# A change to a kernel

A Trainium2 kernel in raw Bass. Each change is traced through the code before it is run; then its result is given, and at the end why.

## The inputs

The reference program's inputs, by name, type and shape:

~~~text
x: float32 [32, 128, 128]
cond_1024: float32 [32, 128]
L0_cond_W: float32 [128, 256]
L0_cond_b: float32 [128]
L0_cond_alpha: float32 [128]
L0_attn_Wq: float32 [128, 128]
L0_attn_bq: float32 [128]
L0_attn_Wk: float32 [128, 128]
L0_attn_bk: float32 [128]
L0_attn_Wv: float32 [128, 128]
L0_attn_bv: float32 [128]
L0_attn_Wo: float32 [128, 128]
L0_attn_bo: float32 [128]
L0_attn_rel_k_emb: float32 [257, 8]
L0_attn_rel_v_emb: float32 [257, 8]
L0_cond2_Wx: float32 [128, 128]
L0_cond2_Wh: float32 [128, 128]
L0_cond2_b: float32 [128]
L0_ffn_router_w: float32 [8, 128]
L0_ffn_expert_w1: float32 [8, 512, 128]
L0_ffn_expert_b1: float32 [8, 512]
L0_ffn_expert_w2: float32 [8, 128, 512]
L0_ffn_expert_b2: float32 [8, 128]
~~~

## The kernel

This version passes the check below. Parts that the changes do not touch are left out, as marked.

~~~python
from contextlib import ExitStack
import concourse.bass as bass
from concourse import mybir
F32 = mybir.dt.float32
BF16 = mybir.dt.bfloat16
F16 = mybir.dt.float16
U32 = mybir.dt.uint32
I32 = mybir.dt.int32
ALU = mybir.AluOpType
ACT = mybir.ActivationFunctionType
AX = mybir.AxisListType
P = 128
B = 32
T = 128
D = 128
H = 16
DH = D // H
QUAD = 4
NHG = H // QUAD
BANK = 512
E = 8
FF = 512
FC = FF // P
TC = BANK // B
NCH = T // TC
JT = BANK // P
GB = 8
# ... lines 28 to 33 left out
MT = NT + 1
REL = 2 * T - 1
NP = 3
KS = NP * NP * DH
def build(nc, a):
    with ExitStack() as ctx:
        def sb(name, shape, dt=F32):
            return ctx.enter_context(nc.sbuf_tensor(name, shape, dt))
        def sem(name):
            return ctx.enter_context(nc.semaphore(name))
        s2_dram = nc.dram_tensor("s2_scratch", (H * B, T, T), F32).ap()
        w2_dram = nc.dram_tensor("w2_scratch", (T * DH, H * B), F32).ap()
        qtb_dram = nc.dram_tensor("qtb_scratch", (NCH, NP, DH * H, BANK), BF16).ap()
# ... lines 47 to 50 left out
        xT = sb("xT", [P, T, B])
        wz, wh = sb("wz", [P, D]), sb("wh", [P, D])
        wq, wk, wv, wo = (sb(n, [P, D]) for n in ("wq", "wk", "wv", "wo"))
        wx2, wh2 = sb("wx2", [P, D]), sb("wh2", [P, D])
        cols = sb("cols", [P, 6])
        bv_bc = sb("bv_bc", [P, D])
        leak = sb("leak", [P, 1])
        hs = sb("hs", [P, T, B])
        OT1 = hs[:].rearrange("p t b -> p (t b)").rearrange("p (b t) -> p b t", t=T)
        att = ctx.enter_context(ExitStack())
        def sba(name, shape, dt=F32):
            return att.enter_context(nc.sbuf_tensor(name, shape, dt))
        VW = NP * (DH + 1)
        V27 = sba("V27", [P, B, H, NP, DH + 1], BF16)
        relv27 = sba("relv27", [P, T, NP, DH + 1], BF16)
# ... lines 66 to 73 stand in the diff
        relkS = sbs("relkS", [KS, REL], BF16)
        relv = sbs("relv", [P, T, DH])
        qf = sbs("qf", [P, B, TC])
        kf = sbs("kf", [P, B, TC])
        qp = [sbs(f"qp{i}", [P, NP, BANK], BF16) for i in range(2)]
        qfull = sbs("qfull", [P, NP, B, T], BF16)
        kfull = sbs("kfull", [P, NP, B, T], BF16)
        QS2 = [sbs(f"QS2_{i}", [KS, H, BANK], BF16) for i in range(2)]
        SETS = TC // 4
# ... lines 83 to 91 stand in the diff
        s_rkw = sem("relative_key_parts_written")
        s_rks = sem("relative_key_stack_loaded")
        s_att_in = sem("attention_weights_loaded")
# ... lines 95 to 103 stand in the diff
        s_kps = sem("key_sums_ready")
        s_qf = sem("queries_copied")
        s_kf = sem("keys_copied")
        s_pc = sem("parts_chain")
        s_qp = sem("query_parts_ready")
        s_kp = sem("key_parts_ready")
        s_qw = [sem(f"query_parts_written{i}") for i in range(2)]
        s_qs = [sem(f"query_stack_loaded{i}") for i in range(2)]
        s_s2 = sem("relative_scores_ready")
        s_s2c = sem("relative_scores_copied")
        s_s2w = [sem(f"relative_scores_written{i}") for i in range(SETS)]
        s_full = sem("full_parts_written")
        s_vps = sem("value_sums_ready")
        s_vf = sem("values_copied")
# ... lines 118 to 155 stand in the diff
                for dst, src in ((wq[:], a["wq"]), (wk[:], a["wk"]), (wv[:], a["wv"]), (wo[:], a["wo"]),
                                 (wx2[:], a["wx2"]), (wh2[:], a["wh2"]),
                                 (ident[:], a["ident"]), (bv_bc[:], a["bv"].partition_broadcast(P))):
                    sp.dma_start(dst, src).then_inc(s_att_in, 16)
                sp.wait_ge(s_rkp, 1)
                for n in range(NP):
# ... lines 162 to 364 stand in the diff
                    link(pool.tensor_copy(parts[1], rest))
                    last(pool.tensor_tensor(parts[2], rest, parts[1], ALU.subtract))
                n_rel = [0]
                def rel_link(op):
                    n_rel[0] += 1
                    op.then_inc(s_rel, 1)
                    pool.wait_ge(s_rel, n_rel[0])
                pool.wait_ge(s_rel_in, 32)
                split([rkp[:, n, :] for n in range(NP)], rk, rel_link, lambda op: op.then_inc(s_rkp, 1))
                for t9 in (V27[:].rearrange("p b h n d -> p (b h) n d"), relv27[:]):
                    pool.memset(t9[:, :, 0, DH:], 1.0)
# ... lines 376 to 407 stand in the diff
                return st4.enter_context(nc.sbuf_tensor(name, shape, dt))
            HH = H // 2
            NU = 2 * GB
            RING = 4
            LEAD = 3
            PAIRS = GB // 2
            PSCALE = 1024.0
            PTh = sb4("PTh", [P, P, T], F16)
            PTl = sb4("PTl", [P, P, T], F16)
            pf = [sb4(f"pf{i}", [P, BANK]) for i in range(2)]
            QS = [sb4(f"QS{i}", [KS, H, 2 * T], BF16) for i in range(2)]
            KSt = [sb4(f"KS{i}", [KS, H, 2 * T], BF16) for i in range(2)]
# ... lines 420 to 422 left out
            wsum = [sb4(f"wsum{i}", [P, H, DH + 1]) for i in range(2)]
# ... lines 424 to 453 left out
            with nc.Block() as block:
                @block.sync
                def _(sp):
# ... lines 457 to 465 left out
                    with sp.Fori(0, 2) as gp:
                        with sp.Fori(0, 2) as gm:
                            g = gp * 2 + gm
                            for u in range(NU):
                                if u % 4 == 0:
                                    sp.wait_ge(s_s1, g * NU + (u - 4 + PRIME))
                                    sp.sem_inc(s_spass, 1)
                                    load_stacks(g, u // 4)
                                sp.wait_ge(s_add, g * NU + u + 1)
                                sp.sem_inc(s_spass, 1)
                                half = u % 2
                                src = s2_in[:, bass.ds(gm * GB + u // 2, 1), half * HH:(half + 1) * HH,
# ... lines 478 to 505 left out
                def _(pe):
# ... lines 507 to 509 left out
                    def content_scores(g, u):
                        bl, half = u // 2, u % 2
                        if u % 4 == 0:
                            p = bl // 2
                            pe.wait_ge(s_qks[p % 2], (g * (PAIRS // 2) + p // 2 + 1) * (32 * NP))
                        pe.wait_ge(s_add, g * NU + u - 1 + RING)
                        x = slice(bl % 2 * T, (bl % 2 + 1) * T)
                        for h in range(HH):
                            mm = pe.matmul(ps[2 * (u % 2) + h // 4][:, h % 4 * T:(h % 4 + 1) * T],
                                           QS[bl // 2 % 2][:, half * HH + h, x],
                                           KSt[bl // 2 % 2][:, half * HH + h, x], start=True, stop=True)
                        mm.then_inc(s_s1, 1)
                    def group(g, last):
                        pe.wait_ge(s_w2n, g * NQC + 1)
                        for s in range(NU + 4):
# ... lines 525 to 528 left out
                            if s < NU:
                                pe.wait_ge(s_exp, g * NU + s + 1)
                                for x in range(2):
# ... lines 532 to 535 left out
                                    for j in range(4):
                                        mm = pe.transpose(ps[4 + x][:, j * T:(j + 1) * T],
                                                          sc[s % RING][:, 4 * x + j, :], ident[:])
                                    mm.then_inc(s_tr, 1)
                            if 3 <= s < NU + 2 and s % 2:
# ... lines 541 to 546 left out
                                for h in range(H):
                                    for part in (PTh, PTl):
                                        mm = pe.matmul(ps[6][:, h * VW:(h + 1) * VW], part[:, bl * H + h, :],
# ... lines 550 to 552 left out
                                mm.then_inc(s_w1, 1)
# ... lines 554 to 559 left out
                        for c in range(NQC + 2):
                            if c < NQC:
# ... lines 562 to 571 left out
                                mm.then_inc(s_w2, 1)
# ... lines 573 to 587 left out
                def _(dve):
# ... lines 589 to 592 left out
                    def normalise(s_chain, links, bank, n, summed, rec, out, ready):
                        parts = ps[bank][:, 0:n * VW].rearrange("p (n x d) -> p n d x", x=NP, d=DH + 1)
                        dve.tensor_reduce(summed[:], parts, AX.X, ALU.add).then_inc(s_chain, 1)
                        dve.wait_ge(s_chain, links + 1)
                        dve.reciprocal(rec[:].unsqueeze(2), summed[:, :, DH:]).then_inc(s_chain, 1)
                        dve.wait_ge(s_chain, links + 2)
                        dve.tensor_tensor(out[:], summed[:, :, 0:DH], rec[:].unsqueeze(2).broadcast_to([P, n, DH]),
                                          ALU.mult).then_inc(ready, 1)
                    def scores(g, u):
                        r = u % RING
                        dve.wait_ge(s_s1, g * NU + u + 1 + PRIME)
                        dve.wait_ge(s_s2l[r], (g * (NU // RING) + u // RING + 1) * 16)
                        dve.wait_ge(s_tr, (g * NU + u + 1) * 2)
                        for x in range(2):
                            op = dve.tensor_tensor(sc[r][:, 4 * x:4 * x + 4, :],
                                                   ps[2 * (u % 2) + x][:].rearrange("p (h k) -> p h k", k=T),
                                                   s2t[r][:, 4 * x:4 * x + 4, :], ALU.add)
                        op.then_inc(s_add, 1)
                        dve.wait_ge(s_add, g * NU + u + 1 + RING)
                        dve.tensor_reduce(mx[r][:], sc[r][:], AX.X, ALU.max).then_inc(s_max, 1)
                    def group(g, last):
                        for s in range(NU + 3):
# ... lines 615 to 624 left out
                            if s < NU:
                                rows = slice(s * HH, s * HH + 4)
                                dve.wait_ge(s_pth, (g * NU + s) * 2 + 1)
                                dve.scalar_tensor_tensor(out=PTl[:, rows, :].rearrange("p h q -> p (h q)"),
                                                         in0=ps[4][:], scalar=PSCALE,
                                                         in1=PTh[:, rows, :].rearrange("p h q -> p (h q)"),
                                                         op0=ALU.mult, op1=ALU.subtract).then_inc(s_ptl, 1)
# ... lines 632 to 644 left out
                def _(act):
# ... lines 646 to 650 left out
                    def numerators(g, u):
                        act.wait_ge(s_sub, g * NU + u + 1)
                        act.activation(sc[u % RING][:], sc[u % RING][:], ACT.Exp, scale=DH ** -0.5).then_inc(s_exp, 1)
# ... lines 654 to 748 left out
        mult = sb("mult", [P, MT])
# ... lines 750 to 816 left out
        with nc.Block() as block:
# ... lines 818 to 846 left out
                def step(i, r, scan_on, route_on):
                    m = i * 2 + r
                    o = 1 - r
                    if not scan_on:
                        pe.wait_ge(s_h2, T + 1)
                    if isinstance(m, int) and m == 1:
                        pe.wait_ge(s_rin, 144)
                        pe.wait_ge(s_init, 1)
                    for j in range(TC):
                        if scan_on:
                            t = m * TC + j
                            pe.matmul(ps[j % 2][:, 0:B], wx2[:], xT[:, bass.ds(t, 1), :], start=True, stop=False)
                            pe.wait_ge(s_h2, t + 1)
                            pe.matmul(ps[j % 2][:, 0:B], wh2[:], before(r, j), start=False, stop=True)\
                              .then_inc(s_r, 1)
                        if not route_on:
                            continue
                        c = m - 1
                        if 2 <= j < 2 + JT:
                            k = j - 2
                            if k == 0:
                                pe.wait_ge(s_slot, c + 1)
                            tile = h2[o][:].rearrange("p t b -> p (t b)")[:, k * P:(k + 1) * P]
                            mm = pe.matmul(ps[2][:, k * E:(k + 1) * E], tile, rwT[:], start=True, stop=True)
                            if k == JT - 1:
                                mm.then_inc(s_lg, 1)
                            mm = pe.transpose(ps[3][:, k * P:(k + 1) * P], tile, ident[:])
                            if k == JT - 1:
                                mm.then_inc(s_rt, 1)
                        if j == 10:
                            pe.wait_ge(s_sel, c + 1)
                            chosen = both[:].rearrange("p j e -> p (j e)")
                            pe.matmul(ps[4][:, 0:JT * E], upper[:], chosen, start=True, stop=True)
                            pe.matmul(ps[4][:, JT * E:2 * JT * E], ones[:], chosen, start=True, stop=True)\
                              .then_inc(s_pos, 1)
# ... lines 882 to 887 left out
                def step(i, r, scan_on, route_on):
                    m = i * 2 + r
                    for j in range(TC):
                        if scan_on:
                            t = m * TC + j
                            act.wait_ge(s_r, t + 1)
                            act.activation(h2[r][:, j, :], ps[j % 2][:, 0:B], ACT.Tanh,
                                           bias=cols[:, 5:6]).then_inc(s_h2, 1)
                        if route_on and j == 9:
                            act.wait_ge(s_ea, m)
                            act.activation(ex[:], lg[:], ACT.Exp).then_inc(s_eb, 1)
# ... lines 899 to 906 left out
                def step(i, r, scan_on, route_on):
                    if not route_on:
                        return
                    m = i * 2 + r
                    c = m - 1
                    o = 1 - r
                    pool.wait_ge(s_slot, c + 2)
                    pool.sem_inc(s_rpass, 1)
                    for k in range(2 * JT):
                        pool.indirect_dma_start(xg_dram, bass.IndirectOffsetOnAxis(slotu[o][:, k:k + 1], 0),
                                                rows[o][:, k, :], None).then_inc(s_sc, 16)
                    pool.wait_ge(s_sc, (c + 1) * (16 * 2 * JT))
                    pool.sem_inc(s_scd, 1)
                steps2(pool, step)
            @block.vector
            def _(dve):
# ... lines 923 to 927 left out
                def step(i, r, scan_on, route_on):
# ... lines 929 to 934 left out
                    def link(op):
                        k[0] += 1
                        op.then_inc(s_v, 1)
                        dve.wait_ge(s_v, c * VLINKS + k[0])
# ... lines 939 to 955 left out
                    dve.tensor_tensor(both[:], sel[:, 0], sel[:, 1], ALU.add).then_inc(s_sel, 1)
# ... lines 957 to 981 left out
                    dve.tensor_reduce(slotf[:], exs[:], AX.X, ALU.add).then_inc(s_slotf, 1)
# ... lines 983 to 1011 left out
        xt = [sb(f"xt{i}", [P, P]) for i in range(2)]
# ... lines 1013 to 1037 left out
        with nc.Block() as block:
            @block.sync
            def _(sp):
                def load(i, k, reused):
# ... lines 1042 to 1045 left out
                    sp.dma_start(xr[k][:], xg_dram[bass.ds(first, P), :]).then_inc(s_xr[k], 16)
# ... lines 1047 to 1052 left out
            def _(pe):
                pe.sem_inc(s_up, 2)
                pe.sem_inc(s_dn, 2)
                def turn(i, k, s):
                    pe.wait_ge(s_xr[k % RX], i * 16 + 16)
                    pe.wait_ge(s_xt, s + 1)
                    pe.transpose(ps[k % 2][:, 0:P], xr[k % RX][:, 0:D], ident[:]).then_inc(s_tx, 1)
                def up(k, s):
# ... lines 1061 to 1063 left out
                    for f in range(FC):
                        mm = pe.matmul(ps[2 + k % 2][:, f * P:(f + 1) * P], w1b[k % 2][:, f * P:(f + 1) * P], xt[k % 2][:],
                                       start=True, stop=True)
                    mm.then_inc(s_up, 1)
# ... lines 1068 to 1070 left out
                def step(i, k, s, has_next, has_second):
                    if has_second:
                        turn(i + (k + 2) // RX, k + 2, s + 2)
                    if has_next:
                        up(k + 1, s + 1)
                    pe.wait_ge(s_hid, s + 3)
                    pe.wait_ge(s_w2r, s + 1)
                    pe.wait_ge(s_yr, s + 1)
                    for f in range(FC):
                        mm = pe.matmul(ps[4 + k % 2][:, 0:D], hid[k % 2][:, f, :], w2b[k % 2][:, f * D:(f + 1) * D],
                                       start=(f == 0), stop=(f == FC - 1))
                    mm.then_inc(s_dn, 1)
                over_tiles(pe, step)
            @block.scalar
            def _(act):
                act.sem_inc(s_hid, 2)
                def gelu(k, s):
                    act.wait_ge(s_up, s + 3)
                    act.wait_ge(s_dn, s + 1)
                    for f in range(FC):
                        op = act.activation(hid[k % 2][:, f, :], ps[2 + k % 2][:, f * P:(f + 1) * P], ACT.Gelu,
                                            bias=w1b[k % 2][:, FF + f:FF + f + 1])
                    op.then_inc(s_hid, 1)
                def weights(k, s):
# ... lines 1095 to 1097 left out
                    act.activation(w1b[k % 2][:].unsqueeze(1), w1a[:, bass.ds(e, 1), :], ACT.Copy).then_inc(s_w1, 1)
# ... lines 1099 to 1102 left out
                def step(i, k, s, has_next, has_second):
                    if has_second:
                        weights(k, s + 2)
                    if has_next:
                        gelu(k + 1, s + 1)
# ... lines 1108 to 1110 left out
                def step(i, k, s, has_next, has_second):
                    pool.wait_ge(s_yr, s + 3)
                    pool.sem_inc(s_tpass, 1)
                    pool.indirect_dma_start(yg_dram, bass.IndirectOffsetOnAxis(xr[k][:, D:].bitcast(U32), 0),
                                            yr[k][:], None).then_inc(s_ys[k], 16)
# ... lines 1116 to 1119 left out
            def _(dve):
                dve.sem_inc(s_xt, 2)
                dve.sem_inc(s_yr, 2)
                def columns(k, s):
                    dve.wait_ge(s_tx, s + 1)
                    dve.wait_ge(s_up, s + 1)
                    dve.tensor_copy(xt[k % 2][:], ps[k % 2][:, 0:P]).then_inc(s_xt, 1)
# ... lines 1127 to 1135 left out
                def step(i, k, s, has_next, has_second):
                    if has_second:
                        columns(k, s + 2)
                    if has_next:
                        weights(k + 1, s + 1)
                    dve.wait_ge(s_dn, s + 3)
                    if not (isinstance(i, int) and i == 0):
                        dve.wait_ge(s_ys[k], i * 16)
                    dve.wait_ge(s_w2r, s + 1)
                    dve.tensor_tensor(yr[k][:], ps[4 + k % 2][:, 0:D], w2b[k % 2][:, FC * D:], ALU.add).then_inc(s_yr, 1)
# ... lines 1146 to 1152 left out
        with nc.Block() as block:
# ... lines 1154 to 1183 left out
            def _(act):
                with act.Fori(0, NCH // 2) as i:
                    for r in range(2):
# ... lines 1187 to 1189 left out
                        act.dma_start(a["out"].rearrange("(c j p) d -> c p j d", j=JT, p=P)[bass.ds(c, 1)]
                                      .rearrange("c p j d -> (c p) j d"), x1r[:, bass.ds(c * JT, JT), :])\
                           .then_inc(s_out[r], 16)
                for r in range(2):
                    act.wait_ge(s_out[r], 16 * (NCH // 2))
def kernel(x, cond_1024, L0_cond_W, L0_cond_b, L0_cond_alpha, L0_attn_Wq, L0_attn_bq, L0_attn_Wk, L0_attn_bk,
           L0_attn_Wv, L0_attn_bv, L0_attn_Wo, L0_attn_bo, L0_attn_rel_k_emb, L0_attn_rel_v_emb,
           L0_cond2_Wx, L0_cond2_Wh, L0_cond2_b, L0_ffn_router_w, L0_ffn_expert_w1, L0_ffn_expert_b1,
           L0_ffn_expert_w2, L0_ffn_expert_b2):
    import numpy as np
    import concourse.bacc as bacc
# ... lines 1201 to 1208 stand in the diff
        "wx2": f(L0_cond2_Wx), "wh2": f(L0_cond2_Wh),
        "cols": np.stack([f(v) for v in (L0_cond_b, L0_cond_alpha, f(L0_attn_bq)[dh], f(L0_attn_bk)[dh], L0_attn_bo,
                                         L0_cond2_b)], axis=1),
        "bv": f(L0_attn_bv),
        "relk": f(L0_attn_rel_k_emb)[REL:0:-1].T,
        "relv": f(L0_attn_rel_v_emb)[REL:0:-1],
        "ident": np.eye(P, dtype=np.float32),
        "w1T": f(L0_ffn_expert_w1).transpose(2, 0, 1),
        "w2T": f(L0_ffn_expert_w2).reshape(E, D, FC, P).transpose(3, 0, 2, 1),
# ... lines 1218 to 1220 left out
        "iota": np.arange(E, dtype=np.float32),
        "upper": np.triu(np.ones((P, P), np.float32), 1),
        "ebase": np.arange(E, dtype=np.float32) * CAP,
        "mult": np.arange(MT, dtype=np.float32) * P,
# ... lines 1225 to 1238 left out
~~~

## The check

Each version is built for the chip and then run in the instruction-level simulator with its race detector on. The run must end, and the outputs must be finite and agree with the reference within bounds. A version can fail by a data race, a semaphore race, a deadlock, NaN or inf, wrong values, a read of memory that it has not written, or a refusal by the build. The simulator fills memory that was never written with NaN and refuses most reads of bytes that still belong to an earlier tile.

## Change 1, to the kernel above

~~~diff
--- before.py
+++ after.py
@@ -66,8 +66,8 @@
         scan = ctx.enter_context(ExitStack())
         def sbs(name, shape, dt=F32):
             return scan.enter_context(nc.sbuf_tensor(name, shape, dt))
-        x0 = sbs("x0", [P, TC, B, 2])
-        h1 = [sbs(f"h1_{i}", [P, TC, B]) for i in range(2)]
+        h0 = sbs("h0", [P, B])
+        xz = [sbs(f"xz{i}", [P, TC, B, 2]) for i in range(2)]
         gl = sbs("gl", [P, B, 2])
         pre = sbs("pre", [P, B, 2])
         rkp = sbs("rkp", [DH, NP, REL], BF16)
@@ -83,9 +83,12 @@
         stage = [sbs(f"s2stage{i}", [P, NHG, 4, T]) for i in range(SETS)]
         rk = stage[0][0:DH].rearrange("p g q k -> p (g q k)")[:, 0:REL]
         vf = [relv[:, i * 4 * H:(i + 1) * 4 * H, :] for i in range(2)] \
-            + [x0[:, 0:TC // 2].rearrange("p t b x -> p (t b x)").rearrange("p (h d) -> p h d", d=DH)]
+            + [xz[0][:, 0:TC // 2].rearrange("p t b x -> p (t b x)").rearrange("p (h d) -> p h d", d=DH)]
         ps = [ctx.enter_context(nc.psum_tensor(f"bank{i}", [P, BANK], F32)) for i in range(8)]
         s_scan_in = sem("scan_inputs_loaded")
+        s_x = [sem(f"inputs_loaded{i}") for i in range(3)]
+        s_xz = [sem(f"paired_inputs_loaded{i}") for i in range(2)]
+        s_wzx = sem("input_sums_ready")
         s_rel_in = sem("relative_tables_loaded")
         s_rel = sem("relative_table_chain")
         s_rkp = sem("relative_key_parts_ready")
@@ -95,9 +98,6 @@
         s_leak = sem("leak_ready")
         s_gpre = sem("gate_sums_ready")
         s_gate = sem("gate_ready")
-        s_hs = sem("states_kept")
-        s_leaked = sem("leaked_state_ready")
-        s_x0 = sem("paired_inputs_ready")
         s_pre = sem("tanh_input_ready")
         s_h = sem("state_ready")
         s_qps = sem("query_sums_ready")
@@ -118,38 +118,31 @@
         s_v0 = sem("value_first_parts_ready")
         s_vrest = sem("value_first_parts_subtracted")
         s_v1p = sem("value_second_parts_ready")
-        s_pass = sem("gpsimd_wait_passed")
         s_spass = sem("sync_wait_passed")
         s_vp = sem("value_parts_ready")
         s2_out = s2_dram.rearrange("(g n) q k -> n g q k", g=NHG)
         PLINKS = 7
         QLINKS = 4
-        def start1(r, j):
-            return h1[r][:, j - 1, :] if j else h1[1 - r][:, TC - 1, :]
+        def state(t):
+            return hs[:, t, :] if t >= 0 else h0[:]
         def write_full(eng, dram, full):
             eng.dma_start(dram.rearrange("n p x -> p n x"), full[:].rearrange("p n b t -> p n (b t)")).then_inc(s_full, 16)
         VG = B // 4
         REL_LINKS = 9
         def v_part(g, n):
             return V27[:, 4 * g:4 * g + 4].rearrange("p b h n d -> p (b h) n d")[:, :, n, 0:DH]
-        def macros(eng, step):
-            step(0, 0, True, False, False)
-            step(0, 1, True, True, False)
-            with eng.Fori(1, NCH // 2) as i:
-                for r in range(2):
-                    step(i, r, True, True, True)
-            step(NCH // 2, 0, False, True, True)
-            step(NCH // 2, 1, False, False, True)
+        def relk_window(t):
+            return relkS[:, T - 1 - t:2 * T - 1 - t]
         with nc.Block() as block:
             @block.sync
             def _(sp):
-                for r in range(2):
-                    sp.sem_inc(s_qw[r], 16)
-                for s in range(SETS):
-                    sp.sem_inc(s_s2w[s], 16)
-                for dst, src in ((wz[:], a["wz"]), (wh[:], a["wh"]), (h1[1][:, TC - 1, :], a["condT"]),
-                                 (cols[:], a["cols"]), (xT[:], a["xT"])):
+                for dst, src in ((wz[:], a["wz"]), (wh[:], a["wh"]), (h0[:], a["condT"]), (cols[:], a["cols"])):
                     sp.dma_start(dst, src).then_inc(s_scan_in, 16)
+                for m in range(2):
+                    ts = slice(m * TC, (m + 1) * TC)
+                    sp.dma_start(xT[:, ts, :], a["xT"][:, ts, :]).then_inc(s_x[m], 16)
+                    sp.dma_start(xz[m][:], a["xz"][:, ts]).then_inc(s_xz[m], 16)
+                sp.dma_start(xT[:, 2 * TC:, :], a["xT"][:, 2 * TC:, :]).then_inc(s_x[2], 16)
                 sp.dma_start(rk, a["relk"]).then_inc(s_rel_in, 16)
                 win = bass.AP(a["relv"].tensor, 0, [[DH, P], [1, T * DH]])
                 sp.dma_start(relv[:].rearrange("p q d -> p (q d)"), win).then_inc(s_rel_in, 16)
@@ -162,203 +155,195 @@
                     sp.dma_start(rk_dram[:, n].rearrange("j d x -> d j x"), rkp[:]).then_inc(s_rkw, 16)
                 sp.wait_ge(s_rkw, 16 * NP)
                 sp.dma_start(relkS[:], rk_dram.rearrange("j i d x -> (j i d) x")).then_inc(s_rks, 16)
-                def write_scores(m, s):
-                    c = m - 2
-                    sp.wait_ge(s_s2c, c * TC + 4 * s + 4 + 4)
-                    sp.sem_inc(s_spass, 1)
-                    sp.dma_start(s2_out[:, :, bass.ds(c * TC + 4 * s, 4), :], stage[s][:]).then_inc(s_s2w[s], 16)
-                def step(i, r, scan_on, proj_on, rel_on):
-                    m = i * 2 + r
-                    before = SETS // 2 if scan_on else 0
-                    if rel_on:
-                        for s in range(before):
-                            write_scores(m, s)
-                    if proj_on:
-                        o = 1 - r
-                        fill = i if r else i - 1
-                        sp.wait_ge(s_qp, m + 1)
-                        sp.sem_inc(s_spass, 1)
-                        sp.dma_start(qtb_dram[bass.ds(m - 1, 1)].rearrange("c i p x -> (c p) i x"), qp[o][:])\
-                          .then_inc(s_qw[o], 16)
-                        sp.wait_ge(s_qw[o], fill * 16 + 32)
-                        sp.sem_inc(s_spass, 1)
-                        if rel_on:
-                            sp.wait_ge(s_s2, (m - 2) * TC + 1)
-                        sp.sem_inc(s_spass, 1)
-                        for n in range(NP):
-                            sp.dma_start(QS2[o][n * NP * DH:(n + 1) * NP * DH], qtb_dram[bass.ds(m - 1, 1)].rearrange(
-                                "c i (d h) x -> (c i d) h x", h=H)).then_inc(s_qs[o], 16)
-                    if proj_on and not scan_on:
+                def load_pairs(m):
+                    sp.wait_ge(s_pre, (m - 1) * TC)
+                    sp.dma_start(xz[m % 2][:], a["xz"][:, m * TC:(m + 1) * TC]).then_inc(s_xz[m % 2], 16)
+                def write_scores(c, s):
+                    sp.wait_ge(s_s2c, c * TC + 4 * s + 4)
+                    sp.dma_start(s2_out[:, :, c * TC + 4 * s:c * TC + 4 * s + 4, :], stage[s][:])\
+                      .then_inc(s_s2w[s], 16)
+                def turn_queries(c):
+                    o = c % 2
+                    sp.wait_ge(s_qp, c + 1)
+                    sp.dma_start(qtb_dram[c].rearrange("i p x -> p i x"), qp[o][:]).then_inc(s_qw[o], 16)
+                    sp.wait_ge(s_qw[o], (c // 2) * 16 + 16)
+                    if c >= 2:
+                        sp.wait_ge(s_s2, (c - 1) * TC)
+                    for n in range(NP):
+                        sp.dma_start(QS2[o][n * NP * DH:(n + 1) * NP * DH],
+                                     qtb_dram[c].rearrange("i (d h) x -> (i d) h x", h=H)).then_inc(s_qs[o], 16)
+                for m in range(NCH + 2):
+                    if 2 <= m < NCH:
+                        load_pairs(m)
+                    for s in range(SETS):
+                        if m >= 2:
+                            write_scores(m - 2, s)
+                        if s == (1 if m < NCH else 0) and 1 <= m <= NCH:
+                            turn_queries(m - 1)
+                    if m == NCH:
                         sp.wait_ge(s_pc, PLINKS * (NCH - 1) + QLINKS)
                         write_full(sp, qbt_dram, qfull)
-                    if rel_on:
-                        for s in range(before, SETS):
-                            write_scores(m, s)
-                macros(sp, step)
                 for s in range(SETS):
-                    sp.wait_ge(s_s2w[s], 16 * NCH + 16)
+                    sp.wait_ge(s_s2w[s], 16 * NCH)
             @block.tensor
             def _(pe):
-                pe.sem_inc(s_s2, 1)
-                pe.wait_ge(s_scan_in, 16 * 5)
-                def project(w, bank, r, lo, n):
-                    return pe.matmul(ps[bank][:, lo * B:(lo + n) * B], w[:], h1[1 - r][:, lo:lo + n, :],
+                pe.wait_ge(s_scan_in, 16 * 4)
+                def project(w, bank, m, lo, n):
+                    return pe.matmul(ps[bank][:, lo * B:(lo + n) * B], w[:], hs[:, m * TC + lo:m * TC + lo + n, :],
                                      start=True, stop=True)
-                def step(i, r, scan_on, proj_on, rel_on):
-                    m = i * 2 + r
-                    if proj_on and not rel_on:
-                        pe.wait_ge(s_att_in, 16 * 8)
-                        pe.wait_ge(s_rks, 16)
-                    if proj_on and not scan_on:
-                        pe.wait_ge(s_h, T + 1)
-                        pe.wait_ge(s_qf, m)
-                        project(wq, 2, r, 0, TC).then_inc(s_qps, 1)
-                        pe.wait_ge(s_kf, m)
-                        project(wk, 3, r, 0, TC).then_inc(s_kps, 1)
-                        pe.wait_ge(s_hs, NCH)
-                        for g in range(VG):
-                            if g >= 2:
-                                pe.wait_ge(s_vf, g - 1)
-                            for j in range(4):
-                                mm = pe.matmul(ps[g % 2][:, j * D:(j + 1) * D], hs[:, :, 4 * g + j], wv[:],
-                                               start=True, stop=True)
-                            mm.then_inc(s_vps, 1)
+                def input_sums(m, lo, n):
+                    if lo == 0:
+                        pe.wait_ge(s_x[min(m, 2)], 16)
+                    pe.matmul(ps[m % 2][:, lo * B:(lo + n) * B], wz[:], xT[:, m * TC + lo:m * TC + lo + n, :],
+                              start=(lo == 0), stop=False, skip_group_check=True)
+                def scores(c, j):
+                    t = c * TC + j
+                    if j == 0:
+                        pe.wait_ge(s_qs[c % 2], (c // 2 + 1) * (16 * NP))
+                    if t >= 4:
+                        pe.wait_ge(s_s2c, t - 3)
+                    for g in range(NHG):
+                        mm = pe.matmul(ps[4 + j % 4][:, g * T:(g + 1) * T], QS2[c % 2][:, 4 * g:4 * g + 4, j::TC],
+                                       relk_window(t), start=True, stop=True)
+                    mm.then_inc(s_s2, 1)
+                input_sums(0, 0, TC)
+                for m in range(NCH):
                     for j in range(TC):
-                        if scan_on:
-                            t = m * TC + j
-                            pe.matmul(ps[j % 2][:, 0:B], wz[:], xT[:, bass.ds(t, 1), :], start=True, stop=False)
-                            pe.wait_ge(s_h, t + 1)
-                            pe.matmul(ps[j % 2][:, 0:B], wh[:], start1(r, j), start=False, stop=True)\
-                              .then_inc(s_gpre, 1)
-                            if proj_on and j < 8:
-                                if j == 0:
-                                    pe.wait_ge(s_qf, m)
-                                if j == 4:
-                                    pe.wait_ge(s_kf, m)
-                                mm = project(wk if j >= 4 else wq, 2 + j // 4, r, 4 * (j % 4), 4)
-                                if j % 4 == 3:
-                                    mm.then_inc(s_kps if j >= 4 else s_qps, 1)
-                        if rel_on:
-                            c = m - 2
-                            if j == 0:
-                                pe.wait_ge(s_qs[r], i * (16 * NP))
-                            pe.wait_ge(s_s2c, c * TC + j + 1)
-                            for g in range(NHG):
-                                mm = pe.matmul(ps[4 + j % 4][:, g * T:(g + 1) * T],
-                                               QS2[r][:, 4 * g:4 * g + 4, j::TC],
-                                               relk_window(c, j), start=True, stop=True)
-                            mm.then_inc(s_s2, 1)
-                def relk_window(c, j):
-                    return relkS[:, bass.ds(c * (-TC) + (T - 1 - j), T)]
-                macros(pe, step)
+                        t = m * TC + j
+                        if t:
+                            pe.wait_ge(s_h, t)
+                        pe.matmul(ps[m % 2][:, j * B:(j + 1) * B], wh[:], state(t - 1), start=False, stop=True,
+                                  skip_group_check=True).then_inc(s_gpre, 1)
+                        if m >= 2:
+                            scores(m - 2, j)
+                        if m >= 1 and j < 8:
+                            if m == 1 and j == 0:
+                                pe.wait_ge(s_att_in, 16 * 8)
+                                pe.wait_ge(s_rks, 16)
+                            if m >= 2 and j == 0:
+                                pe.wait_ge(s_qf, 4 * (m - 1))
+                            if m >= 2 and j == 4:
+                                pe.wait_ge(s_kf, 4 * (m - 1))
+                            mm = project(wk if j >= 4 else wq, 2 + j // 4, m - 1, 4 * (j % 4), 4)
+                            if j % 4 == 3:
+                                mm.then_inc(s_kps if j >= 4 else s_qps, 1)
+                        if 8 <= j < 12 and m + 1 < NCH:
+                            input_sums(m + 1, 4 * (j - 8), 4)
+                pe.wait_ge(s_h, T)
+                pe.wait_ge(s_qf, 4 * (NCH - 1))
+                project(wq, 2, NCH - 1, 0, TC).then_inc(s_qps, 1)
+                pe.wait_ge(s_kf, 4 * (NCH - 1))
+                project(wk, 3, NCH - 1, 0, TC).then_inc(s_kps, 1)
+                for g in range(VG):
+                    if g >= 2:
+                        pe.wait_ge(s_vf, g - 1)
+                    for j in range(4):
+                        mm = pe.matmul(ps[g % 2][:, j * D:(j + 1) * D], hs[:, :, 4 * g + j], wv[:],
+                                       start=True, stop=True)
+                    mm.then_inc(s_vps, 1)
+                for c in (NCH - 2, NCH - 1):
+                    for j in range(TC):
+                        scores(c, j)
             @block.scalar
             def _(act):
-                act.sem_inc(s_h, 1)
-                act.sem_inc(s_qf, 1)
-                act.sem_inc(s_kf, 1)
                 act.preload_act_table_set("sigmoid_and_others")
-                act.wait_ge(s_scan_in, 16 * 5)
-                def step(i, r, scan_on, proj_on, rel_on):
-                    m = i * 2 + r
+                act.wait_ge(s_scan_in, 16 * 4)
+                act.wait_ge(s_leak, 1)
+                act.activation(gl[:, :, 1], h0[:], ACT.Copy, scale=leak[:, 0:1])
+                def copy_part(full, bank, bias, lo, n, done):
+                    act.activation(full[:, :, lo:lo + n].rearrange("p b t -> p t b"),
+                                   ps[bank][:, lo * B:(lo + n) * B].rearrange("p (t b) -> p t b", b=B), ACT.Identity,
+                                   bias=cols[:, bias:bias + 1]).then_inc(done, 1)
+                for m in range(NCH):
                     for j in range(TC):
-                        if scan_on:
-                            t = m * TC + j
-                            act.wait_ge(s_gpre, t + 1)
-                            act.activation(gl[:, :, 0], ps[j % 2][:, 0:B], ACT.Sigmoid, bias=cols[:, 0:1]).then_inc(s_gate, 1)
-                            act.wait_ge(s_pre, t + 1)
-                            act.activation(h1[r][:, j, :], pre[:, :, 1], ACT.Tanh)\
-                               .then_inc(s_h, 1)
-                        if proj_on and j == 4:
-                            act.wait_ge(s_qps, m)
-                            act.wait_ge(s_qp, m)
-                            act.activation(qf[:].rearrange("p b t -> p t b"), ps[2][:].rearrange("p (t b) -> p t b", b=B), ACT.Identity,
-                                           bias=cols[:, 2:3]).then_inc(s_qf, 1)
-                        if proj_on and j == 8:
-                            act.wait_ge(s_kps, m)
-                            act.wait_ge(s_kp, m)
-                            act.activation(kf[:].rearrange("p b t -> p t b"),
-                                           ps[3][:].rearrange("p (t b) -> p t b", b=B), ACT.Identity,
-                                           bias=cols[:, 3:4]).then_inc(s_kf, 1)
-                    if proj_on and not scan_on:
-                        act.wait_ge(s_rel, REL_LINKS)
-                        for s in range(VG + 1):
-                            if s < VG:
-                                act.wait_ge(s_vf, s + 1)
-                                act.activation(v_part(s, 0), vf[s % 3], ACT.Copy).then_inc(s_v0, 1)
-                            if s >= 1:
-                                act.wait_ge(s_vrest, s)
-                                act.activation(v_part(s - 1, 1), vf[(s - 1) % 3], ACT.Copy).then_inc(s_v1p, 1)
-                macros(act, step)
-                act.wait_ge(s_kp, NCH + 1)
+                        t = m * TC + j
+                        act.wait_ge(s_gpre, t + 1)
+                        act.activation(gl[:, :, 0], ps[m % 2][:, j * B:(j + 1) * B], ACT.Sigmoid, bias=cols[:, 0:1])\
+                           .then_inc(s_gate, 1)
+                        act.wait_ge(s_pre, t + 1)
+                        act.activation(hs[:, t, :], pre[:, :, 1], ACT.Tanh).then_inc(s_h, 1)
+                        if t + 1 < T:
+                            act.wait_ge(s_h, t + 1)
+                            act.activation(gl[:, :, 1], hs[:, t, :], ACT.Copy, scale=leak[:, 0:1])
+                        if m >= 1 and 4 <= j < 8:
+                            if j == 4:
+                                act.wait_ge(s_qps, m)
+                                if m >= 2:
+                                    act.wait_ge(s_qp, m - 1)
+                            copy_part(qf, 2, 2, 4 * (j - 4), 4, s_qf)
+                        if m >= 1 and 8 <= j < 12:
+                            if j == 8:
+                                act.wait_ge(s_kps, m)
+                                if m >= 2:
+                                    act.wait_ge(s_kp, m - 1)
+                            copy_part(kf, 3, 3, 4 * (j - 8), 4, s_kf)
+                act.wait_ge(s_qps, NCH)
+                act.wait_ge(s_qp, NCH - 1)
+                copy_part(qf, 2, 2, 0, TC, s_qf)
+                act.wait_ge(s_kps, NCH)
+                act.wait_ge(s_kp, NCH - 1)
+                copy_part(kf, 3, 3, 0, TC, s_kf)
+                act.wait_ge(s_rel, REL_LINKS)
+                for s in range(VG + 1):
+                    if s < VG:
+                        act.wait_ge(s_vf, s + 1)
+                        act.activation(v_part(s, 0), vf[s % 3], ACT.Copy).then_inc(s_v0, 1)
+                    if s >= 1:
+                        act.wait_ge(s_vrest, s)
+                        act.activation(v_part(s - 1, 1), vf[(s - 1) % 3], ACT.Copy).then_inc(s_v1p, 1)
+                act.wait_ge(s_kp, NCH)
                 act.wait_ge(s_pc, PLINKS * NCH)
                 write_full(act, kbt_dram, kfull)
                 act.wait_ge(s_full, 32)
             @block.vector
             def _(dve):
-                dve.sem_inc(s_s2c, 4)
-                dve.wait_ge(s_scan_in, 16 * 5)
+                dve.wait_ge(s_scan_in, 16 * 4)
                 dve.tensor_scalar(leak[:], cols[:, 1:2], -1.0, 1.0, ALU.mult, ALU.add).then_inc(s_leak, 1)
-                dve.wait_ge(s_leak, 1)
-                dve.memset(x0[:, :, :, 0], 0.0)
-                def keep(m, r):
-                    dve.tensor_scalar(hs[:, bass.ds((m - 1) * TC, TC), :], h1[1 - r][:], 1.0, None, ALU.mult)\
-                        .then_inc(s_hs, 1)
-                def step(i, r, scan_on, proj_on, rel_on):
-                    m = i * 2 + r
-                    if isinstance(m, int) and m == 1:
-                        dve.wait_ge(s_rkp, 1)
-                    if proj_on and not scan_on:
-                        dve.wait_ge(s_h, T + 1)
-                        keep(m, r)
-                        dve.wait_ge(s_rel, REL_LINKS)
-                        for s in range(VG + 2):
-                            if s < VG:
-                                dve.wait_ge(s_vps, s + 1)
-                                dve.tensor_tensor(vf[s % 3].rearrange("p (b h) d -> p b (h d)", b=4),
-                                                  ps[s % 2][:].rearrange("p (b e) -> p b e", b=4),
-                                                  bv_bc[:].unsqueeze(1).broadcast_to([P, 4, D]), ALU.add)\
-                                    .then_inc(s_vf, 1)
-                            if 1 <= s <= VG:
-                                g = s - 1
-                                dve.wait_ge(s_v0, g + 1)
-                                dve.tensor_tensor(vf[g % 3], vf[g % 3], v_part(g, 0), ALU.subtract)\
-                                    .then_inc(s_vrest, 1)
-                            if s >= 2:
-                                g = s - 2
-                                dve.wait_ge(s_v1p, g + 1)
-                                dve.tensor_tensor(v_part(g, 2), vf[g % 3], v_part(g, 1), ALU.subtract)\
-                                    .then_inc(s_vp, 1)
-                                dve.wait_ge(s_vp, g + 1)
+                def copy_scores(c, j):
+                    dve.wait_ge(s_s2, c * TC + j + 1)
+                    if c and j % 4 == 0:
+                        dve.wait_ge(s_s2w[j // 4], c * 16)
+                    dve.tensor_copy(stage[j // 4][:, :, j % 4, :],
+                                    ps[4 + j % 4][:].rearrange("p (g k) -> p g k", k=T)).then_inc(s_s2c, 1)
+                for m in range(NCH):
                     for j in range(TC):
-                        if scan_on:
-                            t = m * TC + j
-                            dve.wait_ge(s_h, t + 1)
-                            if j == 0:
-                                dve.tensor_scalar(x0[:, :, :, 1], xT[:, bass.ds(t, TC), :], 1.0, None, ALU.mult)\
-                                    .then_inc(s_x0, 1)
-                                dve.wait_ge(s_x0, m + 1)
-                            dve.tensor_scalar(gl[:, :, 1], start1(r, j), leak[:, 0:1], None,
-                                              ALU.mult).then_inc(s_leaked, 1)
-                            dve.wait_ge(s_leaked, t + 1)
-                            dve.wait_ge(s_gate, t + 1)
-                            dve.tensor_tensor_scan(pre[:].rearrange("p b x -> p (b x)"),
-                                                   x0[:, j].rearrange("p b x -> p (b x)"),
-                                                   gl[:].rearrange("p b x -> p (b x)"), 0.0, ALU.mult, ALU.add)\
-                                .then_inc(s_pre, 1)
-                        if proj_on and scan_on and j == 0:
-                            keep(m, r)
-                        if rel_on:
-                            c = m - 2
-                            dve.wait_ge(s_s2, c * TC + j + 2)
-                            if j % 4 == 0:
-                                dve.wait_ge(s_s2w[j // 4], c * 16 + 16)
-                            dve.tensor_copy(stage[j // 4][:, :, j % 4, :],
-                                            ps[4 + j % 4][:].rearrange("p (g k) -> p g k", k=T)).then_inc(s_s2c, 1)
-                macros(dve, step)
+                        t = m * TC + j
+                        if j == 0:
+                            dve.wait_ge(s_xz[m % 2], (m // 2 + 1) * 16)
+                        if m == 1 and j == 0:
+                            dve.wait_ge(s_rkp, 1)
+                        dve.wait_ge(s_gate, t + 1)
+                        dve.tensor_tensor_scan(pre[:].rearrange("p b x -> p (b x)"),
+                                               xz[m % 2][:, j].rearrange("p b x -> p (b x)"),
+                                               gl[:].rearrange("p b x -> p (b x)"), 0.0, ALU.mult, ALU.add)\
+                            .then_inc(s_pre, 1)
+                        if m >= 2:
+                            copy_scores(m - 2, j)
+                dve.wait_ge(s_pre, T)
+                dve.wait_ge(s_rel, REL_LINKS)
+                for s in range(VG + 2):
+                    if s < VG:
+                        dve.wait_ge(s_vps, s + 1)
+                        dve.tensor_tensor(vf[s % 3].rearrange("p (b h) d -> p b (h d)", b=4),
+                                          ps[s % 2][:].rearrange("p (b e) -> p b e", b=4),
+                                          bv_bc[:].unsqueeze(1).broadcast_to([P, 4, D]), ALU.add)\
+                            .then_inc(s_vf, 1)
+                    if 1 <= s <= VG:
+                        g = s - 1
+                        dve.wait_ge(s_v0, g + 1)
+                        dve.tensor_tensor(vf[g % 3], vf[g % 3], v_part(g, 0), ALU.subtract)\
+                            .then_inc(s_vrest, 1)
+                    if s >= 2:
+                        g = s - 2
+                        dve.wait_ge(s_v1p, g + 1)
+                        dve.tensor_tensor(v_part(g, 2), vf[g % 3], v_part(g, 1), ALU.subtract)\
+                            .then_inc(s_vp, 1)
+                        dve.wait_ge(s_vp, g + 1)
+                for c in (NCH - 2, NCH - 1):
+                    for j in range(TC):
+                        copy_scores(c, j)
             @block.gpsimd
             def _(pool):
-                pool.sem_inc(s_qp, 1)
-                pool.sem_inc(s_kp, 1)
                 def split(parts, rest, link, last):
                     link(pool.tensor_copy(parts[0], rest))
                     link(pool.tensor_tensor(rest, rest, parts[0], ALU.subtract))
@@ -376,32 +361,25 @@
                     rel_link(pool.memset(t9[:, :, 1:, DH:], 0.0))
                 split([relv27[:, :, n, 0:DH] for n in range(NP)], relv[:], rel_link, rel_link)
                 assert n_rel[0] == REL_LINKS
-                def step(i, r, scan_on, proj_on, rel_on):
-                    if not proj_on:
-                        return
-                    m = i * 2 + r
-                    o = 1 - r
-                    fill = i if r else i - 1
-                    ts = bass.ds((m - 1) * TC, TC)
-                    n = [0]
-                    def link(op):
-                        n[0] += 1
-                        op.then_inc(s_pc, 1)
-                        pool.wait_ge(s_pc, (m - 1) * PLINKS + n[0])
-                        pool.sem_inc(s_pass, 1)
-                    pool.wait_ge(s_qf, m + 1)
-                    pool.wait_ge(s_qw[o], fill * 16 + 16)
-                    pool.sem_inc(s_pass, 1)
+                n = [0]
+                def link(op):
+                    n[0] += 1
+                    op.then_inc(s_pc, 1)
+                    pool.wait_ge(s_pc, n[0])
+                for c in range(NCH):
+                    o = c % 2
+                    ts = slice(c * TC, (c + 1) * TC)
+                    copies = 4 * (c + 1) if c < NCH - 1 else 4 * (NCH - 1) + 1
+                    pool.wait_ge(s_qf, copies)
+                    if c >= 2:
+                        pool.wait_ge(s_qw[o], (c // 2) * 16)
                     split([qp[o][:, x, :] for x in range(NP)], qf[:].rearrange("p b t -> p (b t)"), link,
                           lambda op: op.then_inc(s_qp, 1))
-                    pool.wait_ge(s_qp, m + 1)
-                    pool.sem_inc(s_pass, 1)
+                    pool.wait_ge(s_qp, c + 1)
                     link(pool.tensor_copy(qfull[:, :, :, ts], qp[o][:].rearrange("p i (b t) -> p i b t", t=TC)))
-                    pool.wait_ge(s_kf, m + 1)
-                    pool.sem_inc(s_pass, 1)
+                    pool.wait_ge(s_kf, copies)
                     split([kfull[:, x, :, ts] for x in range(NP)], kf[:], link, lambda op: op.then_inc(s_kp, 1))
-                    assert n[0] == PLINKS
-                macros(pool, step)
+                    assert n[0] == PLINKS * (c + 1)
         scan.close()
         with ExitStack() as st4:
             def sb4(name, shape, dt=F32):
@@ -1201,8 +1179,10 @@
     from concourse.bass_utils import run_bass_kernel_spmd
     f = np.asarray
     dh = np.arange(P).reshape(H, DH).T.ravel()
+    xt = f(x).transpose(2, 1, 0)
     arrays = {
-        "xT": f(x).transpose(2, 1, 0),
+        "xT": xt,
+        "xz": np.stack([np.zeros_like(xt), xt], axis=-1),
         "condT": f(cond_1024).T,
         "wh": f(L0_cond_W)[:, :D].T, "wz": f(L0_cond_W)[:, D:].T,
         "wq": f(L0_attn_Wq)[dh].T, "wk": f(L0_attn_Wk)[dh].T, "wv": f(L0_attn_Wv).T, "wo": f(L0_attn_Wo).T,
~~~

### Trace

1. The hunks, in order.
 - SBUF: `x0`, `h1[2]` become `h0` [128,32] and `xz[2]` [128,16,32,2].
 - `vf[2]` moves to `xz[0]`. Semaphores `s_x[3]`, `s_xz[2]`, `s_wzx` come; `s_hs`, `s_leaked`, `s_x0`, `s_pass` go.
 - Sync: `Fori` macros unroll over 8 chunks; all starting `sem_inc` credits go; `xT` loads in three parts, `xz` per chunk.
 - Tensor: `wz` sums go into banks 0/1 per chunk; `wh` accumulates per 32 columns.
 - Scalar: tanh writes `hs` directly, scalar computes the leak term, `qf`/`kf` copies come in four pieces.
 - Vector: only scan, score copies and the value stage stay.
 - GpSimd: unrolled, new thresholds. Host: the array `xz`.

2. Space. In bytes per partition: `xT` 16384, eight weights 4096, `cols` 24, `bv_bc` 512, `leak` 4, `hs` 16384 make 37404. `V27` 27648 and `relv27` 6912 give 71964. `h0` 128, `xz` 8192, `gl`/`pre` 512, `rkp` 1530, `relkS` 510, `relv` 4096, `qf`/`kf` 4096 give 91028. `qp` 6144, `qfull`/`kfull` 49152, `QS2` 32768, `stage` 32768 give 211860. `ident` (declared in unprinted lines, 128 floats) adds 512: 212372. The Trainium skill's SBUF page gives 224 KiB less 16 KiB, which is 212992. Rounding the four odd tensors to 32 bytes adds 44. It fits by under 600 bytes; growth is only 128 bytes (8192+128 against 4096+4096). Other declarations in unprinted lines were there before too.

3. Does the shared accumulation bank hold? `input_sums(0,0,TC)` starts bank 0 over all 512 columns, setting bits; the `wh` matmul with `start=False` adds on columns 32j..32j+31. For m+1, pieces at j=8..11: lo=0 has `start=True`, which clears bits for the whole bank; lo=4,8,12 find the bits clear and overwrite, as the PSUM page states. No other start reaches that bank before the chunk's last `wh`: chunk m+2 starts it again only in the other parity's turn, at j=8 of m+1 for bank m%2, after chunk m ended. Values are right.

4. Bank conflicts on 0/1: scalar reads bank m%2 by sigmoid t; the next `wh` there waits `s_h >= t+1`, issued by tanh t after that sigmoid. `input_sums(m+1)` hits the other bank, whose last reader was sigmoid 16m-1, before `s_h` 16m. The value stage waits `pe.wait_ge(s_h, T)`. Closed.

5. Recurrence. PE step t reads `state(t-1)` after `s_h >= t`; t=0 reads `h0`, covered by `s_scan_in` 64, four loads. `xT`: `s_x[min(m,2)]`, one DMA each. Scan: 0*s+gate = gate, then x*gate + leak*h; with `xz` = (0, x) interleaved and `gl` = (gate, leaked), the same arithmetic.

6. The leak activation has no increment; can the scan read `gl[:,:,1]` early? The scan waits `s_gate >= t+1`, which the later sigmoid on the same engine raises. The PSUM page calls the ScalarE queue strict FIFO, and the increment fires at completion of that later instruction. The old `gl` is free because tanh waited `s_pre >= t+1`. The activation's own input `hs[:, t, :]` has `act.wait_ge(s_h, t + 1)`, and `leak` has `s_leak`. A per-partition pointer scale is a legal ACTIVATE operand by the ScalarE page.

7. `pre`: scan t+1 overwrites while tanh t reads? It needs gate t+1, whose `s_gpre` needed `s_h` t+1 from that tanh. Closed.

8. `xz` refill: `load_pairs(2)` waits `s_pre` 16, so scans of chunk 0 ended; `load_pairs(7)` waits 96, chunks 0..5. Vector waits 16, 16, 32, 32 and so on up to 64, and each increment is issued only after the earlier wait passed.

9. Queries. For m=1, `s_qps` 1 comes at PE j=3, and scalar at j=4 waits 1. Bank 2 is rewritten at m=2 after `s_qf >= 4`; at the tail after 28. Scalar overwrites `qf` at m=2 after `s_qp >= 1`, at the tail after 7. GpSimd waits 4, 8, ..., 28, then 29; scalar gives 7*4+1 = 29. Bank 3 and `kf` count alike, with the final `s_kp` 8.

10. `qp` reuse: c=2 waits `s_qw[0] >= 16`, c=7 waits `s_qw[1] >= 48`; all full earlier writes. The `split` has three links, plus `qfull` and three for keys: 7 = PLINKS. The sync side waits 7*7+4 = 53 for the last `qfull` copy, scalar 56 plus `s_kp` 8.

11. `QS2`: `turn_queries(2)` waits `s_s2` 16, the end of chunk 0, the last reader; c=7 waits 96, chunks through 5. PE waits 48*(c//2+1), all three DMAs. `relk_window(t)` slices 127-t to 255-t, within 255 columns.

12. Scores. Bank 4+j%4 is reused four steps on: `s_s2c >= t-3` means copy t-4 done. `stage` rewriting waits `s_s2w >= 16c`; a write of chunk c waits `s_s2c` 16c+4s+4. The next increment of `s_s2w` follows vector's wait, so no increment can meet the wrong wait. `rk` in `stage[0]` is protected by `s_rkp` at m=1.

13. Could the single sync queue lock? At m=2: load_pairs(2) needs 16 scans; write(0,0), write(0,1) need copies 4 and 8; `turn_queries(1)` needs `s_qp` 2, from scalar j=7 of m=2; then writes 2, 3 finish; `load_pairs(3)` needs 32, long met. Vector m=3 waits for it, but nothing the queue awaits first lies in m=3. At m=7 the same shape holds. At m=8: write(6,0) needs scores(6), which need `turn_queries(6)` issued at m=7; then `turn_queries(7)` needs `s_qp` 8 and `s_s2` 96; scores(7) follow. No cycle.

14. Value stage: vector waits `s_rel` before writing `vf[0]`, `vf[1]` in `relv`; `vf[2]` in `xz[0]` is 8*32*2 = 512 floats = 64*8, last read by scans of m=6, and `s_pre` T is waited. `hs` needs no `keep` now, as tanh wrote it. `s_vf` gates PE's reuse of banks 0/1.

15. Weighed: every removed credit has its threshold lowered to match. The riskiest new access is accumulating `wh` onto pieces written without `start` in a shared bank; `start=(lo == 0)` together with the `s_h` waits closes it. The thin spot left is the tight SBUF total and the scaled Copy. Later unprinted lines that might use a removed name are unseen. The forecast is a pass.

Verdict before the run: it passes the check (chance of passing: 85 in 100).

### Result

The version passed the check. It also gave the right result on a Trainium2 chip.

## Why change 1 passed

A near version failed with a semaphore race:

~~~text
SemaphoreRace: PE (I-217) waits for semaphore $101 inputs_loaded >= 16, which can be met by SP (I-56) (incremented it to 16) and also by SP (I-60) (incremented it to 48): on hardware the wait may pass after either.
~~~

From that version to this one:

~~~diff
--- before.py
+++ after.py
@@ -87,5 +87,5 @@
         ps = [ctx.enter_context(nc.psum_tensor(f"bank{i}", [P, BANK], F32)) for i in range(8)]
         s_scan_in = sem("scan_inputs_loaded")
-        s_x = sem("inputs_loaded")
+        s_x = [sem(f"inputs_loaded{i}") for i in range(3)]
         s_xz = [sem(f"paired_inputs_loaded{i}") for i in range(2)]
         s_wzx = sem("input_sums_ready")
@@ -141,7 +141,7 @@
                 for m in range(2):
                     ts = slice(m * TC, (m + 1) * TC)
-                    sp.dma_start(xT[:, ts, :], a["xT"][:, ts, :]).then_inc(s_x, 16)
+                    sp.dma_start(xT[:, ts, :], a["xT"][:, ts, :]).then_inc(s_x[m], 16)
                     sp.dma_start(xz[m][:], a["xz"][:, ts]).then_inc(s_xz[m], 16)
-                sp.dma_start(xT[:, 2 * TC:, :], a["xT"][:, 2 * TC:, :]).then_inc(s_x, 16)
+                sp.dma_start(xT[:, 2 * TC:, :], a["xT"][:, 2 * TC:, :]).then_inc(s_x[2], 16)
                 sp.dma_start(rk, a["relk"]).then_inc(s_rel_in, 16)
                 win = bass.AP(a["relv"].tensor, 0, [[DH, P], [1, T * DH]])
@@ -194,7 +194,7 @@
                 def input_sums(m, lo, n):
                     if lo == 0:
-                        pe.wait_ge(s_x, 16 * min(m + 1, 3))
+                        pe.wait_ge(s_x[min(m, 2)], 16)
                     pe.matmul(ps[m % 2][:, lo * B:(lo + n) * B], wz[:], xT[:, m * TC + lo:m * TC + lo + n, :],
-                              start=True, stop=False, skip_group_check=True)
+                              start=(lo == 0), stop=False, skip_group_check=True)
                 def scores(c, j):
                     t = c * TC + j
~~~

The change loads `xT` in three DMAs that are in flight together, and `input_sums` must not read a slice before it has landed. The near version put all three on one `s_x` with `pe.wait_ge(s_x, 16 * min(m + 1, 3))`. Its message says the PE wait for 16 "can be met by SP (I-56)", to 16, "and also by SP (I-60)", to 48. I-60 is likely the third load, `xT[:, 2 * TC:, :]`. A count of 16 therefore does not prove that slice 0 is there.

The rule is in the message, and the Trainium skill's DMA page gives the hardware reason: completion is not FIFO per issuing engine, so there should be one semaphore per in-flight slot. Here each load has its own semaphore, and `pe.wait_ge(s_x[min(m, 2)], 16)` can be met by one DMA only.

The same edit holds a second line, `start=(lo == 0)`. By the PSUM page a start clears the written bits of the whole 2 KiB bank on the 32-partition quadrants that the matmul writes, here all of them. With `start=True` on all four pieces, only columns 384 to 511 would still be set after the last piece. The `wh` matmuls on columns 0 to 383 would then overwrite the `wz` sums of chunks 1 to 7. That is not run: the near version stopped at the race.

The trace in hindsight. The forecast was right. Step 5 closed the place of the near fault ("`s_x[min(m, 2)]`, one DMA each"), and step 3 closed the shared bank with `start=(lo == 0)`.

Step 1 has a false line: "only scan, score copies and the value stage stay". The vector block also keeps the `tensor_scalar` that writes `leak`. Nothing later depends on that line.

The recounted totals hold: 212372 bytes against about 208 KiB, 29 query copies, and chain counts 53 and 56.

Step 2 guessed the size of `ident`, whose declaration is left out; the build shows that the kernel fits. The chip run gave the right result, and the simulator run found no race in the leak copy that has no increment of its own.

To carry over. When one load is split into several DMAs in flight together, check that each wait for only some of them names a semaphore that none of the others raises. When PSUM sums are filled piece by piece in one bank, all on the same partitions, and matmuls with `start=False` add onto them after the last piece, check that only the first piece has start set.
